# A change to a kernel

A Trainium2 kernel in raw Bass. Each change is traced through the code before it is run; then its result is given, and at the end why.

## The inputs

From the reference program:

~~~python
kernel_name = 'mk_gnn_ffn_d1_gnn_r8_70e40d'
~~~

The reference program's inputs, by name, type and shape:

~~~text
x: float32 [6250, 256]
src: int32 [206250]
dst: int32 [206250]
edge_type_8: int32 [206250]
L0_gnn_weight: float32 [8, 256, 256]
L0_gnn_h_bias: float32 [256]
L0_gnn_loop_weight: float32 [256, 256]
L0_ffn_attention_mask: float32 [8, 1, 1, 512]
L0_ffn_wr: float32 [256, 1]
L0_ffn_br: float32 [1]
L0_ffn_w1: float32 [256, 1024]
L0_ffn_b1: float32 [1024]
L0_ffn_w2: float32 [1024, 256]
L0_ffn_b2: float32 [256]
~~~

## The kernel

This version passes the check below. Parts that the changes do not touch are left out, as marked.

~~~python
import concourse.bass as bass
from concourse import mybir
from contextlib import ExitStack
P = 128
F32 = mybir.dt.float32
BF16 = mybir.dt.bfloat16
I32 = mybir.dt.int32
ALU = mybir.AluOpType
ACT = mybir.ActivationFunctionType
AX = mybir.AxisListType
def gnn_ffn_program(nc, x, src, dst, edge_type, rel_w, h_bias, loop_w, wr, br, w1, b1, w2, b2, out):
    N, D = x.shape
    E = src.shape[0]
    R = rel_w.shape[0]
    H = w1.shape[1]
    KC = D // P
    HC = H // P
    NB = -(-N // P)
    LAST = N - (NB - 1) * P
    CH = 7
    NCH = NB // CH
    J = 4
    GP = 2
    EP = 128
    GE = J * EP
    WHOLE_PAIR = J * P
    PAIRS_FULL = E // WHOLE_PAIR
    SLOTS = 4
    RD = 3
    RING = RD * SLOTS
    NG_FULL = E // GE
    ROUNDS = -(-(-(-E // GE)) // SLOTS)
    PEEL = (ROUNDS - 1) % RD + 1
    NG = ROUNDS * SLOTS
    NGT = NG + SLOTS
    CONSTS = 7
    GT = 4
    W = P // R
    KR = KC * R
    OPEN = P + W
    PIPE = 2
    STEPS = ROUNDS + NB + PIPE + 1
    FIELD = 64
    DRAIN = PIPE + 1
    SELECTED = max(1, int(0.5 * N)) - 1
    SCALE = 0.7071067811865476
    EPS = 1e-5
    FFN_STEPS = 7
    BANK = 512
    assert NB == NCH * CH and NCH % 2 == 1 and NGT <= GT * P and W * R == P and NB < FIELD
    ctx = ExitStack()
    with ctx:
        def sb(name, shape, dt=F32):
            return ctx.enter_context(nc.sbuf_tensor(name, shape, dt))
        def sem(name):
            return ctx.enter_context(nc.semaphore(name))
        table = nc.dram_tensor("normed_table", [NB * P, D], F32).ap()
        table_chunks = table.rearrange("(c v p) d -> c p v d", p=P, v=CH)
        residual = nc.dram_tensor("residual", [NB * P, D], F32).ap()
# ... lines 60 to 72 left out
        def edge_area(k):
            return flat[:, k * GT * GE:(k + 1) * GT * GE]
        src_s, type_s, dst_s = (edge_area(k).bitcast(I32).rearrange("p (t e) -> p t e", t=GT) for k in range(3))
        src_f, key_s = (edge_area(k).rearrange("p (t e) -> p t e", t=GT) for k in (3, 4))
        def row_area(k, dt=F32):
            a = flat[0:1, k * GP * BANK:(k + 1) * GP * BANK]
            return (a if dt is F32 else a.bitcast(dt)).rearrange("p (h g) -> p h g", h=GP)
        gmin_i, block_i = row_area(0, I32), row_area(1, I32)
        offset_i, parity_i = row_area(2, I32), row_area(3, I32)
        block_f, lowest, highest = row_area(4), row_area(5), row_area(10)
        goal, steps_one, steps_goal, highest_goal, entered = (
            flat[0:1, 11 * GP * BANK + k * BANK // 2:11 * GP * BANK + k * BANK // 2 + n]
            for k, n in enumerate((STEPS, STEPS, STEPS, STEPS, STEPS + 3)))
        ring_rows = messages[:, :, :].rearrange("p s (v d) -> p (s v) d", d=D)
        closed_rows = closed[:, :, :].rearrange("p k n -> p (k n)").rearrange("p (v d) -> p v d", d=D)
        chunk_rows = [ring_rows[:, c * CH:(c + 1) * CH, :] for c in range(NCH - 1)] + [closed_rows[:, 0:CH, :]]
        loop_sb = sb("loop_sb", [P, KC, D])
        normed_x = sb("normed_x", [P, D])
        normed_x_t = sb("normed_x_t", [P, KC, P])
        x_block = sb("x_block", [P, D])
        resid = sb("resid", [P, D])
        position = sb("position", [1, NG], I32)
        round_code = sb("round_code", [1, STEPS], I32)
        many_left_i = sb("many_left_i", [1, 1], I32)
        flag_i = sb("flag_i", [1, 1], I32)
        regular = sb("regular", [P, 1])
        bad = sb("bad", [P, 1])
        violations = sb("violations", [1, 1])
        normed = sb("normed", [P, D])
        normed_t = sb("normed_t", [P, KC, P])
        x1 = sb("x1", [P, D])
        stats = sb("stats", [P, 6])
# ... lines 105 to 109 left out
        one = sb("one", [P, 1])
        ident = sb("ident", [P, P])
        iota0 = sb("iota0", [P, P])
        part = sb("part", [P, 1])
# ... lines 114 to 121 left out
        def areas(of):
            at = [0]
            def take(n, dt=F32):
                a = of[:, at[0]:at[0] + n]
                at[0] += n
                return a if dt is F32 else a.bitcast(dt)
            return take
# ... lines 129 to 142 left out
        before = rt(P)
# ... lines 144 to 148 left out
        banks = [ctx.enter_context(nc.psum_tensor(f"bank{i}", [P, BANK], F32)) for i in range(8)]
# ... lines 150 to 171 left out
        loop_turned = sem("loop_turned")
        loop_t_ready = sem("loop_t_ready")
# ... lines 174 to 192 left out
        agg_taken = sem("agg_taken")
# ... lines 194 to 199 left out
        ffn_turned = sem("ffn_turned")
        ffn_norm_t = sem("ffn_norm_t")
        ffn_up = sem("ffn_up")
        ffn_gelu = sem("ffn_gelu")
        ffn_down = sem("ffn_down")
        ffn_done = sem("ffn_done")
        general_in = sem("general_in")
        general_pads = sem("general_pads")
# ... lines 208 to 212 left out
        general_message = sem("general_message")
        general_shift = sem("general_shift")
        general_onehot = sem("general_onehot")
        general_summed = sem("general_summed")
        general_added = sem("general_added")
        pick_step = sem("pick_step")
        counts_in = sem("counts_in")
        counts_out = sem("counts_out")
        output_ready = sem("output_ready")
        written = sem("written")
        def phases(eng, i):
            at = slice(i, i + 1) if isinstance(i, int) else bass.ds(i, 1)
            code = eng.value_load(round_code[0:1, at], min_val=0, max_val=8 * FIELD - 1)
            bits = [(code >> (FIELD.bit_length() - 1 + n)) & 1 for n in range(3)]
            leaving = code & (FIELD - 1)
            following = leaving + bits[2]
            entering = following + bits[1]
            return bits, [b.with_bounds(min_val=0, max_val=NB - 1) for b in (entering, following, leaving)], entering + bits[0]
        block = ctx.enter_context(nc.Block())
        @block.sync
        def _(sp):
            full_tiles = NG_FULL // P
            rest = NG_FULL - full_tiles * P
            sp.wait_ge(pads_set, 3)
            for a, to in ((dst, dst_s), (src, src_s), (edge_type, type_s)):
                sp.dma_start(to[:, 0:full_tiles, :], a[0:full_tiles * P * GE].rearrange("(t p e) -> p t e", p=P, e=GE)).then_inc(edges_in, 16)
                sp.dma_start(to[0:rest, full_tiles, :], a[full_tiles * P * GE:NG_FULL * GE].rearrange("(p e) -> p e", e=GE)).then_inc(edges_in, 16)
                sp.dma_start(to[rest:rest + 1, full_tiles, 0:E - NG_FULL * GE],
                             a[NG_FULL * GE:E].rearrange("(p e) -> p e", p=1)).then_inc(edges_in, 16)
            sp.dma_start(loop_sb[:, :, :], loop_w.rearrange("(k p) o -> p k o", p=P)).then_inc(loop_in, 16)
            def store(c):
                sp.wait_ge(norm_ready, c + 1)
                sp.dma_start(table_chunks[c], chunk_rows[c]).then_inc(stored, 16)
# ... lines 246 to 264 left out
            sp.wait_ge(stored, 16 * NCH)
            sp.dma_start(normed_x[:, :], table_blocks[0]).then_inc(normed_x_in, 16)
            sp.dma_start(x_block[:, :], x_blocks[0]).then_inc(x_block_in, 16)
            def next_block(b, rows, of):
                sp.wait_ge(loop_turned, b)
                sp.dma_start(normed_x[:, :], table_blocks[b]).then_inc(normed_x_in, 16)
                sp.wait_ge(agg_taken, b + 1)
                sp.dma_start(x_block[0:rows, :], of).then_inc(x_block_in, 16)
            def keep_residual(b):
                sp.wait_ge(resid_ready, b + 1)
                sp.dma_start(residual_blocks[b], resid[:, :]).then_inc(resid_stored, 16)
                sp.wait_ge(resid_stored, 16 * b + 16)
                sp.sem_inc(resid_free, 1)
# ... lines 278 to 283 left out
            for u in range(SLOTS):
                sp.wait_ge(pair_summed[u], ROUNDS)
            sp.wait_ge(agg_ready, NB + 1)
            for c in range(NCH):
# ... lines 288 to 296 left out
        def _(pool):
# ... lines 298 to 308 left out
            pool.dma_start(closed_rows[0:LAST, CH - 1, :], x[(NB - 1) * P:N, :]).then_inc(x_last_in, 16)
            nc.gpsimd.memset(ident[:, :], 0.0).then_inc(node_pad_set, 1)
            nc.gpsimd.memset(eps[:, :], EPS).then_inc(consts, 1)
            nc.gpsimd.memset(zero[:, :], 0.0).then_inc(consts, 1)
# ... lines 313 to 324 left out
            def gather(g):
                if g >= RING:
                    pool.wait_ge(pair_summed[g % SLOTS], (g - RING) // SLOTS + 1)
                for j in range(J):
                    pool.indirect_dma_start(messages[0:EP, g % RING, j * D:(j + 1) * D], None, table,
                                            bass.IndirectOffsetOnAxis(ap=gather_rows[0:EP, g, j:j + 1], axis=0)).then_inc(gathered[g % RING], 16)
# ... lines 331 to 337 left out
            def general_load(g, whole):
                for to, a in ((edge_src, src), (edge_type_i, edge_type), (edge_dst, dst)):
                    for first, n, parts in (((0, J, P),) if whole else ((0, (E - g * WHOLE_PAIR) // P, P),
                                                                       ((E - g * WHOLE_PAIR) // P, 1, (E - g * WHOLE_PAIR) % P))):
                        if n == 0 or parts == 0:
                            continue
                        piece = a[0:PAIRS_FULL * WHOLE_PAIR].rearrange("(g j p) -> g p j", p=P, j=J)[g] if whole else \
                            a[g * WHOLE_PAIR + first * P:g * WHOLE_PAIR + first * P + n * parts].rearrange("(j p) -> p j", p=parts)
                        pool.dma_start(to[0:parts, first:first + n], piece,
                                       allow_slow_non_contiguous=True).then_inc(general_in, 16)
            def general_gather():
                for j in range(J):
                    pool.indirect_dma_start(general_rows_sb[:, j * D:(j + 1) * D], None, table,
                                            bass.IndirectOffsetOnAxis(ap=edge_src[:, j:j + 1], axis=0),
                                            bounds_check=last_row).then_inc(general_rows, 16)
# ... lines 353 to 373 left out
        def _(act):
            for s in (ffn_norm_t, ffn_gelu, slot_cleared):
                act.sem_inc(s, 1)
            def deviate_chunk(c):
                act.wait_ge(norm_step, 2 * CH * (c + 1))
                nc.scalar.activation(chunk_deviation[:, c, :], chunk_moments[:, c, :, 1], ACT.Sqrt, bias=eps[:, 0:1]).then_inc(norm_deviation, 1)
            def norm_chunk(c):
                act.wait_ge(norm_scaled, 2 * c + 2)
                act.sem_inc(wait_carrier, 1)
                for v in range(CH):
                    last = nc.scalar.activation(chunk_rows[c][:, v, :], chunk_rows[c][:, v, :], ACT.Identity,
                                                bias=chunk_shift[:, c, v:v + 1], scale=chunk_rstd[:, c, v:v + 1])
                last.then_inc(norm_ready, 1)
            def take_tables(kind):
                for n in range(kind * GT, (kind + 1) * GT):
                    k, t = n // GT, n % GT
                    to = (gather_rows, keys)[k]
                    width = min(P, NGT - t * P)
                    act.wait_ge(slab_turned, n + 1)
                    nc.scalar.activation(to[0:EP, t * P:t * P + width, :].rearrange("p g j -> p j g"),
                                         banks[n % 2][0:EP, :].rearrange("p (j g) -> p j g", j=J)[:, :, 0:width],
                                         ACT.Copy).then_inc(slab_taken, 1)
            act.wait_ge(consts, CONSTS)
            deviate_chunk(0)
            for c in range(NCH):
# ... lines 399 to 401 left out
                if c == 1:
                    act.wait_ge(edges_in, 16 * 9)
                    nc.scalar.activation(src_f, src_s, ACT.Copy).then_inc(src_f_ready, 1)
                if c == 3:
                    take_tables(0)
            take_tables(1)
            def close(b):
                slot = (b & 1) * OPEN
                act.wait_ge(carried, b + 1)
                act.wait_ge(agg_ready, b + 1)
                act.sem_inc(wait_carrier, 1)
                nc.scalar.activation(closed[:, :, :], sums[:, :, bass.ds(slot, P)], ACT.Copy).then_inc(closed_ready, 1)
                act.wait_ge(loop_turned, b + 1)
                nc.scalar.activation(normed_x_t[:, :, :].rearrange("p k n -> p (k n)"), banks[4][:, 0:D],
                                     ACT.Copy).then_inc(loop_t_ready, 1)
                act.wait_ge(closed_ready, b + 1)
                act.sem_inc(wait_carrier, 1)
                nc.scalar.activation(sums[:, :, bass.ds(slot, OPEN)], zero[:, 0:1].unsqueeze(1).broadcast_to([P, KR, OPEN]),
                                     ACT.Copy).then_inc(slot_cleared, 1)
            def ffn_deviate_and_turn(b):
                act.wait_ge(ffn_step, FFN_STEPS * b + 3)
                nc.scalar.activation(deviation[:, :], moments[:, 1:2], ACT.Sqrt, bias=eps[:, 0:1]).then_inc(ffn_deviation, 1)
                act.wait_ge(ffn_turned, b + 2)
                act.wait_ge(ffn_up, b + 1)
                nc.scalar.activation(normed_t[:, :, :].rearrange("p k n -> p (k n)"), banks[4][:, 0:D],
                                     ACT.Copy).then_inc(ffn_norm_t, 1)
            def ffn_activate(b):
                act.wait_ge(ffn_up, b + 2)
                act.wait_ge(ffn_down, b + 1)
                for m in range(HC):
                    last = nc.scalar.activation(hidden[:, m, :], banks[5 + m // 4][:, m % 4 * P:(m % 4 + 1) * P],
                                                ACT.Gelu_apprx_tanh, bias=b1_col[:, m:m + 1])
                last.then_inc(ffn_gelu, 1)
            act.wait_ge(small_in, 16 * 5)
            act.wait_ge(tables_ready, 1)
            nc.scalar.activation(acc[:, :, :], bias_b[:, :].unsqueeze(1).broadcast_to([P, NB, D]), ACT.Copy).then_inc(acc_ready, 1)
            def finish_round(i):
                (enters, follows, _), blocks, _ = phases(act, i)
                with act.If(enters > 0):
                    close(blocks[0])
                with act.If(follows > 0):
                    ffn_deviate_and_turn(blocks[1])
                    ffn_activate(blocks[1])
            with act.Fori(1, ROUNDS) as i:
                finish_round(i)
            for n in range(DRAIN):
                finish_round(ROUNDS + n)
            many_left = act.value_load(many_left_i[0:1, 0:1], min_val=0, max_val=1)
            with act.If(many_left > 0):
                with act.Fori(ROUNDS + DRAIN, STEPS) as i:
                    finish_round(i)
        @block.tensor
        def _(pe):
            for s in (ffn_turned, ffn_up, ffn_down, agg_ready):
                pe.sem_inc(s, 1)
            pe.wait_ge(consts, CONSTS)
            def turn_tables(k):
                slab = (src_f, key_s)[k]
                pe.wait_ge((src_f_ready, keys_flat)[k], 1)
                for t in range(GT):
                    n = k * GT + t
                    if n > 1:
                        pe.wait_ge(slab_taken, n - 1)
                    for j in range(J):
                        last = nc.tensor.transpose(banks[n % 2][0:EP, j * P:(j + 1) * P], slab[:, t, j * EP:(j + 1) * EP], ident[:, :])
                    last.then_inc(slab_turned, 1)
            turn_tables(0)
            pe.wait_ge(keys_flat, 1)
            for h, bank in ((0, 4), (1, 7)):
                for t in range(GT):
                    last = nc.tensor.matmul(banks[bank][0:1, t * P:(t + 1) * P], gmin[:, t, h:h + 1],
                                            ident[:, :], start=True, stop=True)
            last.then_inc(spread, 1)
            turn_tables(1)
            pe.wait_ge(bad_ready, 1)
            pe.wait_ge(slab_taken, 2 * GT)
            nc.tensor.matmul(banks[0][:, 0:1], one_rows, bad[:, :], start=True, stop=True).then_inc(bad_total, 1)
            pe.wait_ge(tables_ready, 1)
            def general_pair(g):
                for j in range(J):
# ... lines 482 to 484 left out
                    for k in range(KC):
                        last = nc.tensor.transpose(banks[5][:, k * P:(k + 1) * P],
                                                   general_rows_sb[:, j * D + k * P:j * D + (k + 1) * P], ident[:, :])
                    last.then_inc(general_turned, 1)
                    pe.wait_ge(general_t, n + 1)
                    for q in range(4):
                        for k in range(KC):
                            last = nc.tensor.matmul(banks[q][:, :], normed_t[:, k, :], rel_sb[:, k, q * BANK:(q + 1) * BANK],
                                                    start=(k == 0), stop=(k == KC - 1))
                    last.then_inc(general_products, 1)
                pe.wait_ge(general_message, J * g + J + 1)
                pe.sem_inc(wait_carrier, 1)
                with pe.Fori(0, NB) as b:
                    n = g * NB + b
                    pe.wait_ge(general_onehot, n + 1)
                    for j in range(J):
                        last = nc.tensor.matmul(banks[4][:, 0:D], onehot[:, SLOTS - 1, j, :], general_messages[:, j * D:(j + 1) * D],
                                                start=(j == 0), stop=(j == J - 1))
                    last.then_inc(general_summed, 1)
            flag = pe.value_load(flag_i[0:1, 0:1], min_val=0, max_val=1)
            with pe.If(flag > 0):
                pe.wait_ge(rel_in, 16 * KC)
                with pe.Fori(0, PAIRS_FULL + 1) as g:
                    general_pair(g)
            def sum_pair(i, u, turn, use):
                slot = turn * SLOTS + u
                pe.wait_ge(onehot_ready[u // 2], i + 1)
                pe.wait_ge(gathered[slot], 16 * J * (use + 1))
                if not isinstance(i, int) or i > 0:
                    pe.wait_ge(sum_taken[u], 2 * i)
                for h in range(GP):
                    for k in range(KC):
                        for e in range(J // GP):
                            j = h * (J // GP) + e
                            last = nc.tensor.matmul(banks[u][:, h * D + k * P:h * D + (k + 1) * P],
                                                    messages[0:EP, slot, j * D + k * P:j * D + (k + 1) * P], onehot[0:EP, u, j, :],
                                                    start=(e == 0), stop=(e == J // GP - 1))
                last.then_inc(pair_summed[u], 1)
            def loop_turn(b):
                pe.wait_ge(normed_x_in, 16 * b + 16)
                pe.wait_ge(agg_taken, b + 1)
                for k in range(KC):
                    last = nc.tensor.transpose(banks[4][:, k * P:(k + 1) * P], normed_x[:, k * P:(k + 1) * P], ident[:, :])
                last.then_inc(loop_turned, 1)
            def relation_products(b):
                pe.wait_ge(closed_ready, b + 1)
                pe.wait_ge(loop_t_ready, b + 1)
                pe.wait_ge(ffn_norm_t, b + 1)
                for n in range(KR):
                    k, r = n // R, n % R
                    last = nc.tensor.matmul(banks[4][:, 0:D], closed[:, n, :], rel_sb[:, k, r * D:(r + 1) * D],
                                            start=(n == 0), stop=False)
                for k in range(KC):
                    last = nc.tensor.matmul(banks[4][:, 0:D], normed_x_t[:, k, :], loop_sb[:, k, :],
                                            start=False, stop=(k == KC - 1))
                last.then_inc(agg_ready, 1)
            def ffn_turn(b):
                pe.wait_ge(ffn_norm, b + 1)
                pe.wait_ge(ffn_norm_t, b + 1)
                for k in range(KC):
                    last = nc.tensor.transpose(banks[4][:, k * P:(k + 1) * P], normed[:, k * P:(k + 1) * P], ident[:, :])
                last.then_inc(ffn_turned, 1)
            def ffn_first(b):
                pe.wait_ge(ffn_norm_t, b + 2)
                pe.wait_ge(ffn_gelu, b + 1)
                for m in range(HC):
                    for k in range(KC):
                        last = nc.tensor.matmul(banks[5 + m // 4][:, m % 4 * P:(m % 4 + 1) * P],
                                                w1_sb[:, k, m * P:(m + 1) * P], normed_t[:, k, :],
                                                start=(k == 0), stop=(k == KC - 1))
                last.then_inc(ffn_up, 1)
            def ffn_second(b):
                pe.wait_ge(ffn_gelu, b + 2)
                pe.wait_ge(ffn_done, 2 * b + 1)
                for m in range(HC):
                    last = nc.tensor.matmul(banks[7][:, 0:D], hidden[:, m, :], w2_sb[:, m, :],
                                            start=(m == 0), stop=(m == HC - 1))
                last.then_inc(ffn_down, 1)
            def tensor_round(i, sum_one):
                (enters, follows, leaves), blocks, _ = phases(pe, i)
                sum_one(0)
                with pe.If(leaves > 0):
                    ffn_second(blocks[2])
                sum_one(1)
                with pe.If(enters > 0):
                    loop_turn(blocks[0])
                sum_one(2)
                with pe.If(follows > 0):
                    ffn_turn(blocks[1])
                sum_one(3)
                with pe.If(follows > 0):
                    ffn_first(blocks[1])
                with pe.If(enters > 0):
                    relation_products(blocks[0])
            for u in range(SLOTS):
                sum_pair(0, u, 0, 0)
            pe.wait_ge(rel_in, 16 * KC)
            pe.wait_ge(ffn_w_in, 32)
            pe.wait_ge(loop_in, 16)
            for i in range(1, PEEL):
                tensor_round(i, lambda u: sum_pair(i, u, i % RD, i // RD))
            with pe.Fori(0, (ROUNDS - PEEL) // RD) as m:
                for v in range(RD):
                    tensor_round(RD * m + PEEL + v, lambda u: sum_pair(RD * m + PEEL + v, u, (PEEL + v) % RD, m + (PEEL + v) // RD))
            for n in range(DRAIN):
                tensor_round(ROUNDS + n, lambda u: None)
            many_left = pe.value_load(many_left_i[0:1, 0:1], min_val=0, max_val=1)
            with pe.If(many_left > 0):
                with pe.Fori(ROUNDS + DRAIN, STEPS) as i:
                    tensor_round(i, lambda u: None)
            for r in range(8):
                pe.wait_ge(counts_in, r + 1)
                nc.tensor.matmul(banks[0][:, 0:15], one_rows, pick_counts[:, :], start=True, stop=True).then_inc(counts_out, 1)
            pe.wait_ge(counts_in, 9)
            nc.tensor.matmul(banks[0][:, 0:1], one_rows, above_count[:, :], start=True, stop=True)
            nc.tensor.matmul(banks[1][:, 0:NB], one_rows, tied[:, :], start=True, stop=True)
            nc.tensor.matmul(banks[2][:, 0:NB], before[:, :], tied[:, :], start=True, stop=True).then_inc(counts_out, 1)
        @block.vector
        def _(dve):
            V = nc.vector
            count = {}
            for s in (agg_taken, ffn_done, resid_free):
                dve.sem_inc(s, 1)
            def link(s, ins):
                count[s.name] = count.get(s.name, 0) + 1
                ins.then_inc(s, 1)
                dve.wait_ge(s, count[s.name])
            def moments_of(c):
                for v in range(CH):
                    V.bn_stats(chunk_stats[:, c, v, :], chunk_rows[c][:, v, :]).then_inc(norm_step, 1)
                dve.wait_ge(norm_step, 2 * CH * c + CH)
                dve.sem_inc(wait_carrier, 1)
                for v in range(CH):
                    V.bn_aggr(chunk_moments[:, c, v, :], chunk_stats[:, c, v, :]).then_inc(norm_step, 1)
            def factors_of(c):
                dve.wait_ge(norm_deviation, c + 1)
                V.reciprocal(chunk_rstd[:, c, :], chunk_deviation[:, c, :]).then_inc(norm_scaled, 1)
                dve.wait_ge(norm_scaled, 2 * c + 1)
                V.scalar_tensor_tensor(chunk_shift[:, c, :], chunk_moments[:, c, :, 0], -1.0, chunk_rstd[:, c, :], ALU.mult, ALU.mult).then_inc(norm_scaled, 1)
            def index(ins):
                link(index_step, ins)
            def row(ins):
                link(row_step, ins)
            def index_stage():
# ... lines 629 to 634 left out
                whole = GP * (GT - 1)
                index(V.tensor_reduce(first[:, 0:whole], dst_g[:, 0:whole, :], AX.X, ALU.min))
                index(V.tensor_reduce(first[:, whole:], key_g[:, whole:, :], AX.X, ALU.min))
                index(V.tensor_reduce(span, dst_g, AX.X, ALU.max))
                index(V.tensor_scalar_min(first, first, float(N - 1)))
                index(V.tensor_tensor(span, span, first, ALU.subtract))
                index(V.tensor_tensor(key_g, dst_g, first.unsqueeze(2).broadcast_to([P, GT * GP, GE // GP]), ALU.subtract))
                V.scalar_tensor_tensor(key_g, type_g, float(W), key_g, ALU.mult, ALU.add).then_inc(keys_flat, 1)
                index(V.tensor_scalar(span, span, float(W), None, ALU.is_ge))
                index(V.tensor_reduce(bad[:, :], span, AX.X, ALU.add))
            def window_stage():
# ... lines 646 to 651 left out
                row(V.tensor_scalar(offset_i, gmin_i, P - 1, None, ALU.bitwise_and))
                row(V.tensor_scalar(block_i, gmin_i, P.bit_length() - 1, None, ALU.logical_shift_right))
                row(V.tensor_scalar(parity_i, block_i, 1, None, ALU.bitwise_and))
                row(V.scalar_tensor_tensor(offset_i, parity_i, float(OPEN), offset_i, ALU.mult, ALU.add))
                row(V.scalar_tensor_tensor(position[:, :], offset_i[:, 1, 0:NG], 512.0, offset_i[:, 0, 0:NG], ALU.mult, ALU.add))
                row(V.tensor_copy(block_f, block_i))
            def order_stage():
                row(V.memset(goal, float(NB)))
                row(V.tensor_copy(goal[:, 0:ROUNDS], block_f[:, 0, 0:NG].rearrange("p (i u) -> p i u", u=SLOTS)[:, :, 1]))
                row(V.memset(goal[:, 0:1], 0.0))
                row(V.memset(steps_one, 1.0))
                row(V.memset(steps_goal, 0.0))
                row(V.tensor_tensor_scan(highest_goal, goal, steps_goal, 0.0, ALU.max, ALU.max))
                row(V.memset(entered[:, 0:3], 0.0))
                row(V.tensor_tensor_scan(entered[:, 3:3 + STEPS], steps_one, highest_goal, 0.0, ALU.add, ALU.min))
                e = [entered[:, n:n + STEPS] for n in range(4)]
                row(V.tensor_scalar(steps_goal, e[2], float(FIELD), None, ALU.mult))
                row(V.scalar_tensor_tensor(steps_goal, e[3], float(FIELD), steps_goal, ALU.mult, ALU.add))
                row(V.scalar_tensor_tensor(steps_goal, e[1], float(2 * FIELD), steps_goal, ALU.mult, ALU.add))
                row(V.scalar_tensor_tensor(round_code[:, :], e[0], float(1 - 4 * FIELD), steps_goal, ALU.mult, ALU.add))
                row(V.tensor_scalar(many_left_i[:, :], entered[:, 3 + ROUNDS + DRAIN - 3:3 + ROUNDS + DRAIN - 2], float(NB), None, ALU.is_lt))
                by_round = [a[:, 0, 0:NG].rearrange("p (i u) -> p i u", u=SLOTS) for a in (lowest, highest)]
                past, now = (entered[:, 2 + n:2 + n + ROUNDS].unsqueeze(2) for n in range(2))
                row(V.tensor_copy(by_round[0][:, :, 0:1], past))
                row(V.tensor_copy(by_round[0][:, :, 1:4], now.broadcast_to([1, ROUNDS, 3])))
                row(V.tensor_scalar(by_round[1][:, :, 0:2], past.broadcast_to([1, ROUNDS, 2]), 1.0, None, ALU.add))
                row(V.tensor_scalar(by_round[1][:, :, 2:4], now.broadcast_to([1, ROUNDS, 2]), 1.0, None, ALU.add))
                for h in range(GP):
                    of_groups = block_f[:, h, 0:NG]
                    row(V.tensor_tensor(lowest[:, 1, 0:NG], lowest[:, 0, 0:NG], of_groups, ALU.is_gt))
                    row(V.tensor_tensor(highest[:, 1, 0:NG], of_groups, highest[:, 0, 0:NG], ALU.is_gt))
                    row(V.tensor_tensor(lowest[:, 1, 0:NG], lowest[:, 1, 0:NG], highest[:, 1, 0:NG], ALU.add))
                    row(V.tensor_reduce(violations[:, :], lowest[:, 1, 0:NG], AX.X, ALU.add))
                    row(V.tensor_tensor(bad[0:1, :], bad[0:1, :], violations[:, :], ALU.add))
                dve.sem_inc(bad_ready, 1)
            def load_moments(c):
                if c < NCH - 1:
                    dve.wait_ge(x_in[c], 16)
                else:
                    dve.wait_ge(x_last_in, 32)
                moments_of(c)
# ... lines 693 to 702 left out
            row(V.tensor_scalar(regular[:, :], banks[0][:, 0:1], 0.0, None, ALU.is_equal))
            row(V.tensor_scalar(flag_i[:, :], regular[0:1, :], -1.0, 1.0, ALU.mult, ALU.add))
            dve.sem_inc(tables_ready, 1)
            def build(i, half):
                at = slice(SLOTS * i + 2 * half, SLOTS * i + 2 * half + 2) if isinstance(i, int) else \
                    bass.ds(SLOTS * i + 2 * half, 2)
                V.tensor_tensor(onehot[0:EP, 2 * half:2 * half + 2, :, :].rearrange("p u j c -> p (u j) c"),
                                iota0[0:EP, :].unsqueeze(1).broadcast_to([EP, 2 * J, P]),
                                keys[0:EP, at, :].rearrange("p g j -> p (g j)").unsqueeze(2).broadcast_to([EP, 2 * J, P]),
                                ALU.is_equal).then_inc(onehot_ready[half], 1)
# ... lines 713 to 716 left out
            with dve.If(flag > 0):
# ... lines 718 to 720 left out
                def general_pair(g):
# ... lines 722 to 725 left out
                    for j in range(J):
                        n = J * g + j
                        V.tensor_scalar(of_relation[:, :], iota0[:, 0:R], edge_type_f[:, j:j + 1], None, ALU.is_equal).then_inc(general_cast, 1)
                        dve.wait_ge(general_turned, n + 1)
                        V.tensor_copy(normed_t[:, :, :].rearrange("p k n -> p (k n)"), banks[5][:, 0:D]).then_inc(general_t, 1)
                        dve.wait_ge(general_products, n + 1)
                        for r in range(R):
# ... lines 733 to 743 left out
                    with dve.Fori(0, NB) as b:
# ... lines 745 to 749 left out
                        for j in range(J):
                            last = V.tensor_scalar(onehot[:, SLOTS - 1, j, :], iota0[:, :], shifted[:, j:j + 1], None, ALU.is_equal)
                        last.then_inc(general_onehot, 1)
                        dve.wait_ge(general_summed, n + 1)
                        V.scalar_tensor_tensor(acc[:, b, :], banks[4][:, 0:D], SCALE, acc[:, b, :],
                                               ALU.mult, ALU.add).then_inc(general_added, 1)
                with dve.Fori(0, PAIRS_FULL + 1) as g:
                    general_pair(g)
                dve.wait_ge(general_added, (PAIRS_FULL + 1) * NB + 1)
            def add_pair(i, u):
# ... lines 760 to 775 left out
                for h in range(GP):
                    if h:
                        dve.wait_ge(sum_taken[u], 2 * i + 1)
                    V.scalar_tensor_tensor(sums[:, :, bass.ds(to[h], W)],
                                           banks[u][:, h * D:(h + 1) * D].rearrange("p (n m) -> p n m", m=W),
                                           regular[:, 0:1], sums[:, :, bass.ds(to[h], W)],
                                           ALU.mult, ALU.add).then_inc(sum_taken[u], 1)
            def carry(b, all_added):
                slot = (b & 1) * OPEN
                for s, n in all_added:
                    dve.wait_ge(s, n)
                dve.wait_ge(slot_cleared, b + 1)
                V.tensor_tensor(sums[:, :, bass.ds(OPEN - slot, W)], sums[:, :, bass.ds(slot + P, W)],
                                sums[:, :, bass.ds(OPEN - slot, W)], ALU.add).then_inc(carried, 1)
                dve.wait_ge(carried, b + 1)
                dve.sem_inc(wait_carrier, 1)
            def step(b, n, ins):
                ins.then_inc(ffn_step, 1)
                dve.wait_ge(ffn_step, FFN_STEPS * b + n)
            def ffn_enter(b):
                dve.wait_ge(agg_ready, b + 2)
                dve.wait_ge(x_block_in, 16 * b + 16)
                V.scalar_tensor_tensor(x1[:, :], banks[4][:, 0:D], SCALE, x_block[:, :], ALU.mult, ALU.add).then_inc(agg_taken, 1)
                dve.wait_ge(agg_taken, b + 2)
                step(b, 1, V.tensor_tensor(x1[:, :], x1[:, :], acc[:, b, :], ALU.add))
                V.bn_stats(stats[:, :], x1[:, :]).then_inc(ffn_step, 1)
                dve.wait_ge(ffn_step, FFN_STEPS * b + 2)
                dve.sem_inc(wait_carrier, 1)
                step(b, 3, V.bn_aggr(moments[:, :], stats[:, :]))
                dve.wait_ge(ffn_deviation, b + 1)
                step(b, 4, V.reciprocal(rstd[:, 0:1], deviation[:, :]))
                dve.wait_ge(ffn_turned, b + 1)
                V.tensor_scalar(normed[:, :], x1[:, :], moments[:, 0:1], rstd[:, 0:1],
                                ALU.subtract, ALU.mult).then_inc(ffn_norm, 1)
                dve.wait_ge(ffn_norm, b + 1)
                dve.wait_ge(resid_free, b + 1)
                V.tensor_tensor(resid[:, :], x1[:, :], normed[:, :], ALU.add).then_inc(resid_ready, 1)
                dve.wait_ge(resid_ready, b + 1)
                dve.sem_inc(ffn_step, 1)
                V.tensor_tensor_reduce(out=x1[:, :], in0=normed[:, :], in1=wr_b[:, :], scale=1.0, scalar=0.0,
                                       op0=ALU.mult, op1=ALU.add, accum_out=w_block[:, 0:1]).then_inc(ffn_step, 1)
                dve.wait_ge(ffn_step, FFN_STEPS * b + 6)
                V.tensor_scalar(w_all[:, bass.ds(b, 1)], w_block[:, 0:1], br_b[:, 0:1], None, ALU.add).then_inc(ffn_step, 1)
            def ffn_leave(b):
                dve.wait_ge(ffn_step, FFN_STEPS * b + 7)
                dve.wait_ge(ffn_down, b + 2)
                V.tensor_tensor(acc[:, b, :], banks[7][:, 0:D], b2_b[:, :], ALU.add).then_inc(ffn_done, 1)
                dve.wait_ge(ffn_done, 2 * b + 2)
                V.tensor_scalar(acc[:, b, :], acc[:, b, :], w_all[:, bass.ds(b, 1)],
                                None, ALU.mult).then_inc(ffn_done, 1)
            def finish_round(i, add_one, all_added, wait_cleared):
                (enters, follows, leaves), blocks, entered_after = phases(dve, i)
                add_one(0)
                with dve.If(enters > 0):
                    carry(blocks[0], all_added)
                with dve.If(follows > 0):
                    ffn_enter(blocks[1])
                add_one(1)
                with dve.If(leaves > 0):
                    ffn_leave(blocks[2])
                if wait_cleared:
                    dve.wait_ge(slot_cleared, entered_after + 1)
                    dve.sem_inc(wait_carrier, 1)
                add_one(2)
                add_one(3)
            def routing_constants():
                link(pick_step, V.tensor_scalar(before[:, :], iota0[:, :], part[:, 0:1], None, ALU.is_gt))
                link(pick_step, V.memset(zeros[:, :], 0.0))
                link(pick_step, V.tensor_scalar(real[:, :], part[:, :], float(LAST), None, ALU.is_lt))
                link(pick_step, V.tensor_scalar(pad_key[:, :], real[:, :], 40000.0, -40000.0, ALU.mult, ALU.add))
                link(pick_step, V.tensor_scalar(digits[:, :], iota0[:, 0:15], 1.0, None, ALU.add))
                link(pick_step, V.memset(tie_base[:, 0:1], 0.0))
                link(pick_step, V.memset(floor_[:, :], -32768.0))
# ... lines 849 to 851 left out
            dve.wait_ge(acc_ready, 1)
            with dve.Fori(1, ROUNDS) as i:
                finish_round(i, lambda u: add_pair(i, u), ((sum_taken[0], 2 * (i + 1)),), True)
            for n in range(DRAIN):
                finish_round(ROUNDS + n, lambda u: None, ((sum_taken[SLOTS - 1], 2 * ROUNDS),), False)
                if n == 0:
                    routing_constants()
            many_left = dve.value_load(many_left_i[0:1, 0:1], min_val=0, max_val=1)
            with dve.If(many_left > 0):
                with dve.Fori(ROUNDS + DRAIN, STEPS) as i:
                    finish_round(i, lambda u: None, ((sum_taken[SLOTS - 1], 2 * ROUNDS),), False)
            dve.wait_ge(ffn_done, 2 * NB + 1)
            w_bits = w_all[:, :].bitcast(I32)
            link(pick_step, V.tensor_scalar(sign_i[:, :], w_bits, 31, 0x7FFFFFFF, ALU.arith_shift_right, ALU.bitwise_and))
# ... lines 866 to 871 left out
            def radix_round(r, keys, shift):
                link(pick_step, V.tensor_scalar(candidates[:, :], digits[:, :], float(1 << shift), floor_[:, 0:1], ALU.mult, ALU.add))
                link(pick_step, V.tensor_tensor(compared[:, :, :], keys.unsqueeze(1).broadcast_to([P, 15, NB]),
                                                candidates[:, :].unsqueeze(2).broadcast_to([P, 15, NB]), ALU.is_ge))
                V.tensor_reduce(pick_counts[:, :], compared[:, :, :], AX.X, ALU.add).then_inc(counts_in, 1)
                dve.wait_ge(counts_out, r + 1)
                link(pick_step, V.tensor_scalar(reached[:, :], banks[0][:, 0:15], float(SELECTED), None, ALU.is_ge))
                link(pick_step, V.tensor_reduce(passed[:, :], reached[:, :], AX.X, ALU.add))
                link(pick_step, V.scalar_tensor_tensor(floor_[:, :], passed[:, :], float(1 << shift), floor_[:, :], ALU.mult, ALU.add))
# ... lines 881 to 902 left out
            for b in range(NB):
# ... lines 904 to 906 left out
                V.scalar_tensor_tensor(acc[:, b, :], acc[:, b, :], keep[:, b:b + 1], chunk_rows[c][:, v, :],
                                       ALU.mult, ALU.add).then_inc(output_ready, 1)
_NAMES = ["x", "src", "dst", "edge_type_8", "L0_gnn_weight", "L0_gnn_h_bias", "L0_gnn_loop_weight",
          "L0_ffn_wr", "L0_ffn_br", "L0_ffn_w1", "L0_ffn_b1", "L0_ffn_w2", "L0_ffn_b2"]
def kernel(**inputs):
# ... lines 912 to 917 left out
    for name in _NAMES:
        a = _np.ascontiguousarray(inputs[name])
        arrays[f"in_{name}"] = a
        args.append(nc.dram_tensor(f"in_{name}", a.shape, _mybir.dt.from_np(a.dtype), kind="ExternalInput").ap())
    shape = _np.shape(inputs["x"])
    args.append(nc.dram_tensor("node_out", shape, _mybir.dt.float32, kind="ExternalOutput").ap())
# ... lines 924 to 927 left out
~~~

## The check

Each version is built for the chip and then run in the instruction-level simulator with its race detector on. The run must end, and the outputs must be finite and agree with the reference within bounds. A version can fail by a data race, a semaphore race, a deadlock, NaN or inf, wrong values, a read of memory that it has not written, or a refusal by the build. The simulator fills memory that was never written with NaN and refuses most reads of bytes that still belong to an earlier tile.

## Change 1, to the kernel above

~~~diff
--- before.py
+++ after.py
@@ -38,7 +38,7 @@
     W = P // R
     KR = KC * R
     OPEN = P + W
-    PIPE = 2
+    PIPE = 3
     STEPS = ROUNDS + NB + PIPE + 1
     FIELD = 64
     DRAIN = PIPE + 1
@@ -82,7 +82,7 @@
         block_f, lowest, highest = row_area(4), row_area(5), row_area(10)
         goal, steps_one, steps_goal, highest_goal, entered = (
             flat[0:1, 11 * GP * BANK + k * BANK // 2:11 * GP * BANK + k * BANK // 2 + n]
-            for k, n in enumerate((STEPS, STEPS, STEPS, STEPS, STEPS + 3)))
+            for k, n in enumerate((STEPS, STEPS, STEPS, STEPS, STEPS + PIPE + 1)))
         ring_rows = messages[:, :, :].rearrange("p s (v d) -> p (s v) d", d=D)
         closed_rows = closed[:, :, :].rearrange("p k n -> p (k n)").rearrange("p (v d) -> p v d", d=D)
         chunk_rows = [ring_rows[:, c * CH:(c + 1) * CH, :] for c in range(NCH - 1)] + [closed_rows[:, 0:CH, :]]
@@ -222,12 +222,13 @@
         written = sem("written")
         def phases(eng, i):
             at = slice(i, i + 1) if isinstance(i, int) else bass.ds(i, 1)
-            code = eng.value_load(round_code[0:1, at], min_val=0, max_val=8 * FIELD - 1)
-            bits = [(code >> (FIELD.bit_length() - 1 + n)) & 1 for n in range(3)]
+            code = eng.value_load(round_code[0:1, at], min_val=0, max_val=16 * FIELD - 1)
+            bits = [(code >> (FIELD.bit_length() - 1 + n)) & 1 for n in range(PIPE + 1)]
             leaving = code & (FIELD - 1)
-            following = leaving + bits[2]
+            rising = leaving + bits[3]
+            following = rising + bits[2]
             entering = following + bits[1]
-            return bits, [b.with_bounds(min_val=0, max_val=NB - 1) for b in (entering, following, leaving)], entering + bits[0]
+            return bits, [b.with_bounds(min_val=0, max_val=NB - 1) for b in (entering, following, rising, leaving)], entering + bits[0]
         block = ctx.enter_context(nc.Block())
         @block.sync
         def _(sp):
@@ -411,13 +412,13 @@
                 act.wait_ge(agg_ready, b + 1)
                 act.sem_inc(wait_carrier, 1)
                 nc.scalar.activation(closed[:, :, :], sums[:, :, bass.ds(slot, P)], ACT.Copy).then_inc(closed_ready, 1)
-                act.wait_ge(loop_turned, b + 1)
-                nc.scalar.activation(normed_x_t[:, :, :].rearrange("p k n -> p (k n)"), banks[4][:, 0:D],
-                                     ACT.Copy).then_inc(loop_t_ready, 1)
                 act.wait_ge(closed_ready, b + 1)
                 act.sem_inc(wait_carrier, 1)
                 nc.scalar.activation(sums[:, :, bass.ds(slot, OPEN)], zero[:, 0:1].unsqueeze(1).broadcast_to([P, KR, OPEN]),
                                      ACT.Copy).then_inc(slot_cleared, 1)
+                act.wait_ge(loop_turned, b + 1)
+                nc.scalar.activation(normed_x_t[:, :, :].rearrange("p k n -> p (k n)"), banks[7][:, 0:D],
+                                     ACT.Copy).then_inc(loop_t_ready, 1)
             def ffn_deviate_and_turn(b):
                 act.wait_ge(ffn_step, FFN_STEPS * b + 3)
                 nc.scalar.activation(deviation[:, :], moments[:, 1:2], ACT.Sqrt, bias=eps[:, 0:1]).then_inc(ffn_deviation, 1)
@@ -436,12 +437,13 @@
             act.wait_ge(tables_ready, 1)
             nc.scalar.activation(acc[:, :, :], bias_b[:, :].unsqueeze(1).broadcast_to([P, NB, D]), ACT.Copy).then_inc(acc_ready, 1)
             def finish_round(i):
-                (enters, follows, _), blocks, _ = phases(act, i)
+                (enters, follows, rises, _), blocks, _ = phases(act, i)
                 with act.If(enters > 0):
                     close(blocks[0])
+                with act.If(rises > 0):
+                    ffn_activate(blocks[2])
                 with act.If(follows > 0):
                     ffn_deviate_and_turn(blocks[1])
-                    ffn_activate(blocks[1])
             with act.Fori(1, ROUNDS) as i:
                 finish_round(i)
             for n in range(DRAIN):
@@ -520,15 +522,16 @@
                                                     messages[0:EP, slot, j * D + k * P:j * D + (k + 1) * P], onehot[0:EP, u, j, :],
                                                     start=(e == 0), stop=(e == J // GP - 1))
                 last.then_inc(pair_summed[u], 1)
-            def loop_turn(b):
+            def loop_turn(b, left):
                 pe.wait_ge(normed_x_in, 16 * b + 16)
-                pe.wait_ge(agg_taken, b + 1)
+                pe.wait_ge(ffn_done, 2 * left + 1)
                 for k in range(KC):
-                    last = nc.tensor.transpose(banks[4][:, k * P:(k + 1) * P], normed_x[:, k * P:(k + 1) * P], ident[:, :])
+                    last = nc.tensor.transpose(banks[7][:, k * P:(k + 1) * P], normed_x[:, k * P:(k + 1) * P], ident[:, :])
                 last.then_inc(loop_turned, 1)
             def relation_products(b):
                 pe.wait_ge(closed_ready, b + 1)
                 pe.wait_ge(loop_t_ready, b + 1)
+                pe.wait_ge(agg_taken, b + 1)
                 pe.wait_ge(ffn_norm_t, b + 1)
                 for n in range(KR):
                     k, r = n // R, n % R
@@ -561,19 +564,19 @@
                                             start=(m == 0), stop=(m == HC - 1))
                 last.then_inc(ffn_down, 1)
             def tensor_round(i, sum_one):
-                (enters, follows, leaves), blocks, _ = phases(pe, i)
+                (enters, follows, rises, leaves), blocks, _ = phases(pe, i)
                 sum_one(0)
                 with pe.If(leaves > 0):
-                    ffn_second(blocks[2])
+                    ffn_second(blocks[3])
                 sum_one(1)
+                with pe.If(rises > 0):
+                    ffn_first(blocks[2])
+                sum_one(2)
                 with pe.If(enters > 0):
-                    loop_turn(blocks[0])
-                sum_one(2)
+                    loop_turn(blocks[0], blocks[2])
+                sum_one(3)
                 with pe.If(follows > 0):
                     ffn_turn(blocks[1])
-                sum_one(3)
-                with pe.If(follows > 0):
-                    ffn_first(blocks[1])
                 with pe.If(enters > 0):
                     relation_products(blocks[0])
             for u in range(SLOTS):
@@ -662,16 +665,17 @@
                 row(V.memset(steps_one, 1.0))
                 row(V.memset(steps_goal, 0.0))
                 row(V.tensor_tensor_scan(highest_goal, goal, steps_goal, 0.0, ALU.max, ALU.max))
-                row(V.memset(entered[:, 0:3], 0.0))
-                row(V.tensor_tensor_scan(entered[:, 3:3 + STEPS], steps_one, highest_goal, 0.0, ALU.add, ALU.min))
-                e = [entered[:, n:n + STEPS] for n in range(4)]
-                row(V.tensor_scalar(steps_goal, e[2], float(FIELD), None, ALU.mult))
-                row(V.scalar_tensor_tensor(steps_goal, e[3], float(FIELD), steps_goal, ALU.mult, ALU.add))
-                row(V.scalar_tensor_tensor(steps_goal, e[1], float(2 * FIELD), steps_goal, ALU.mult, ALU.add))
-                row(V.scalar_tensor_tensor(round_code[:, :], e[0], float(1 - 4 * FIELD), steps_goal, ALU.mult, ALU.add))
-                row(V.tensor_scalar(many_left_i[:, :], entered[:, 3 + ROUNDS + DRAIN - 3:3 + ROUNDS + DRAIN - 2], float(NB), None, ALU.is_lt))
+                row(V.memset(entered[:, 0:PIPE + 1], 0.0))
+                row(V.tensor_tensor_scan(entered[:, PIPE + 1:PIPE + 1 + STEPS], steps_one, highest_goal, 0.0, ALU.add, ALU.min))
+                e = [entered[:, n:n + STEPS] for n in range(PIPE + 2)]
+                row(V.tensor_scalar(steps_goal, e[3], float(FIELD), None, ALU.mult))
+                row(V.scalar_tensor_tensor(steps_goal, e[4], float(FIELD), steps_goal, ALU.mult, ALU.add))
+                row(V.scalar_tensor_tensor(steps_goal, e[2], float(2 * FIELD), steps_goal, ALU.mult, ALU.add))
+                row(V.scalar_tensor_tensor(steps_goal, e[1], float(4 * FIELD), steps_goal, ALU.mult, ALU.add))
+                row(V.scalar_tensor_tensor(round_code[:, :], e[0], float(1 - 8 * FIELD), steps_goal, ALU.mult, ALU.add))
+                row(V.tensor_scalar(many_left_i[:, :], entered[:, PIPE + 1 + ROUNDS:PIPE + 2 + ROUNDS], float(NB), None, ALU.is_lt))
                 by_round = [a[:, 0, 0:NG].rearrange("p (i u) -> p i u", u=SLOTS) for a in (lowest, highest)]
-                past, now = (entered[:, 2 + n:2 + n + ROUNDS].unsqueeze(2) for n in range(2))
+                past, now = (entered[:, PIPE + n:PIPE + n + ROUNDS].unsqueeze(2) for n in range(2))
                 row(V.tensor_copy(by_round[0][:, :, 0:1], past))
                 row(V.tensor_copy(by_round[0][:, :, 1:4], now.broadcast_to([1, ROUNDS, 3])))
                 row(V.tensor_scalar(by_round[1][:, :, 0:2], past.broadcast_to([1, ROUNDS, 2]), 1.0, None, ALU.add))
@@ -824,7 +828,7 @@
                 V.tensor_scalar(acc[:, b, :], acc[:, b, :], w_all[:, bass.ds(b, 1)],
                                 None, ALU.mult).then_inc(ffn_done, 1)
             def finish_round(i, add_one, all_added, wait_cleared):
-                (enters, follows, leaves), blocks, entered_after = phases(dve, i)
+                (enters, follows, _, leaves), blocks, entered_after = phases(dve, i)
                 add_one(0)
                 with dve.If(enters > 0):
                     carry(blocks[0], all_added)
@@ -832,7 +836,7 @@
                     ffn_enter(blocks[1])
                 add_one(1)
                 with dve.If(leaves > 0):
-                    ffn_leave(blocks[2])
+                    ffn_leave(blocks[3])
                 if wait_cleared:
                     dve.wait_ge(slot_cleared, entered_after + 1)
                     dve.sem_inc(wait_carrier, 1)
~~~

### Trace

1. The diff, hunk by hunk.
 - `PIPE` 2→3, so `STEPS` gains 1 and `DRAIN` becomes 4.
 - `entered` is `STEPS + PIPE + 1` long, inside `flat[0:1, ...]`.
 - `phases`: four bits, and blocks (entering, following, rising, leaving).
 - ACT `close`: the clear of `sums` goes before the `loop_turned` wait; the copy reads bank 7.
 - ACT round: enter, rise (`ffn_activate`), follow.
 - PE `loop_turn`: bank 7, waits `ffn_done` instead of `agg_taken`; `relation_products` gains the `agg_taken` wait.
 - PE round: leave, rise (`ffn_first`), enter (`loop_turn`), follow (`ffn_turn`), `relation_products`.
 - `order_stage`: new coefficients and offsets.
 - DVE: leave uses `blocks[3]`.

2. Sizes. `rel_sb` is used in four slices of 512 and `GP*D` fills one bank, so D=256, KC=2, R=8, W=16. `ring_rows` has 12·4=48 rows and holds (NCH-1)·7 of them. NCH=7 gives 42, which fits; 9 would give 56. The scratch area needs at least 11·1024+4·256=12288 elements, so NB=49 is consistent if it lies over `acc` (49·256=12544); the line that defines `flat` is left out. `take_tables` needs a positive width at t=3, so NGT>384. With NGT≤512, ROUNDS is 96 to 127. `STEPS` ≤ 127+49+4=180, and `entered` ≤ 184 < 256, so it stays in its own field.

3. Is the code decoded correctly? With e[n][i]=entered[i+n], the coefficients are e4:64, e3:64, e2:128, e1:256, e0:1-512. Hence code = e0 + 64(e4-e3) + 128(e3-e2) + 256(e2-e1) + 512(e1-e0). The shifts are 6..9 and the maximum is 1023. Leaving=e0, rising=e1, following=e2, entering=e3, after=e4. The chain is exact in fp32. `past` and `now` start at 3 and 4, one before and at the scan's first result, as 2 and 3 did.

4. Does the tail finish? `many_left` tests entered[4+ROUNDS], the count after step ROUNDS. A block entering there leaves at ROUNDS+3, the last drain step. In the worst case the 49th block enters at ROUNDS+48 and leaves at ROUNDS+51, below STEPS=ROUNDS+53.

5. Bank 7. `ffn_second(b)` writes it, `ffn_leave` reads it and raises `ffn_done`. `loop_turn` waits for `2*left+1` with left=e1, the count of blocks left including this round. After e1 blocks `ffn_done` is 1+2·e1, so all reads are over. In the other direction, `relation_products` waits `loop_t_ready` b+1, the ACT read, before the next round's `ffn_second`. The early `spread` rows in bank 7 precede `tables_ready`, which PE awaits. No bank conflict appears.

6. Bank 4. `relation_products(b)` waits `agg_taken` b+1 (DVE read of b-1) and `ffn_norm_t` b+1 (ACT read of the turn of b-1). `ffn_turn(b-1)` waits `ffn_norm`, which comes after `agg_taken` on DVE. `loop_turn` no longer writes here, so its dropped wait is not missed.

7. `normed_t`, `hidden`, banks 5 and 6. ACT overwrites `normed_t` for b after `ffn_up` b+1, meaning `ffn_first(b-1)`; PE issues that no later than the same round, before `ffn_turn(b)`. `ffn_first(b)` waits `ffn_norm_t` b+2 and `ffn_gelu` b+1. `hidden` is rewritten after `ffn_down` b+1, and `ffn_second(b-1)` is first in that round. `normed_x_t` is rewritten after `loop_turned` b+1, behind `relation_products(b-1)` in PE program order; the Trainium skill states that matmuls complete in order.

8. The clear moved earlier in `close`: it still waits `closed_ready` b+1, the copy out of the same slot. DVE's `slot_cleared` waits only come true sooner.

9. Can the new wait close a cycle? Take a round i with enter, follow and leave all set. DVE order: `carry`, `ffn_enter`, add 1, `ffn_leave`. `ffn_enter` waits `ffn_deviation`. ACT issues that in the follow part, behind `close`, which waits `act.wait_ge(loop_turned, b + 1)`. PE raises `loop_turned` in `loop_turn`, which first waits `ffn_done` for the block leaving in round i. DVE raises that in `ffn_leave`, behind `ffn_enter`. This is a real cycle: DVE→ACT→PE→DVE. Before the change `loop_turn` waited `agg_taken`, raised ahead of the deviation, so no such cycle stood there.

10. When does that round occur? It needs blocks entered at steps i, i-1 and i-3. With any bit clear it opens: no leave means `ffn_done` already stands at 2·e1+1; no follow means DVE goes straight to `ffn_leave`; no enter means ACT reaches the deviation directly.

11. Entry steps by hand. `goal[i]` is the block of the first edge of group 4i+1, edge 2048i+512. ROUNDS of at least 96 for 49 blocks gives about two rounds or more per block. If a block holds about 4096 edges, count k is reached at ceil(2k-0.25)=2k. First trips: entries 2, 4, 6, follow at 3, rise at 4, leave at 5. Round 4 has enter and rise, round 5 follow and leave. In the middle, entry 50 finds the block of 48 rising, the block of 46 already out (leave at 49). At the end, with 98 rounds, entries are 96 and 98=ROUNDS, with leaves at 99 and 101. Enter and follow never meet.

12. Could the spacing shrink to 1 after a 2? A boundary more than 512 edges late moves an entry to an odd step; a run of such late entries that returns to time gives i-3, i-1, i and hangs. So does unsorted `dst`, where a large rest enters one per step from ROUNDS on. The 16-node window per half group and the round checks in `order_stage` point to sorted, even `dst`. The drawn edge counts are not printed.

13. SP. `next_block` waits `loop_turned` b, then `agg_taken` b+1. Both are raised as before relative to the loads. The SP loop lines are left out.

14. Forecast. Arithmetic, banks and buffers close. The riskiest new item is the `ffn_done` wait in `loop_turn`, which closes a three-engine cycle only where entries fall at i-3, i-1 and i. The regular two-round spacing that the sizes imply avoids it, and the new stage split suits exactly that spacing. A pass is somewhat more likely; the alternative is a hang.

Verdict before the run: it passes the check (chance of passing: 60 in 100).

### Result

The version passed the check. It also gave the right result on a Trainium2 chip.

## Why change 1 passed

A near version failed with a data race:

~~~text
PsumBankConflict: PSUM bank conflict (core 0): DVE READ(bank7) and the earlier PE WRITE(bank7) both use PSUM bank 7, partitions 0-31, and nothing orders them: the earlier instruction is PE instruction #301 and engine DVE is only synchronized with PE instructions through #283.
Prior Instruction I-6975 :  PE Matmult out=[dt.float32@bank7_set+384:[[512, 128], [1, 128]]] in=[dt.float32@ident_set:[[128, 128], [1, 128]], dt.float32@normed_set+128:[[256, 128], [1, 128]]] start_tensor_calc=True stop_tensor_calc=True is_transpose=True tile_size=(128, 128) tile_position=(0, 0)  update:S[ffn_turned]++1
[cut]
~~~

From that version to this one (the hunks that bear on the fault; one other is left out):

~~~diff
--- before.py
+++ after.py
@@ -418,5 +418,5 @@
                                      ACT.Copy).then_inc(slot_cleared, 1)
                 act.wait_ge(loop_turned, b + 1)
-                nc.scalar.activation(normed_x_t[:, :, :].rearrange("p k n -> p (k n)"), banks[4][:, D:2 * D],
+                nc.scalar.activation(normed_x_t[:, :, :].rearrange("p k n -> p (k n)"), banks[7][:, 0:D],
                                      ACT.Copy).then_inc(loop_t_ready, 1)
             def ffn_deviate_and_turn(b):
@@ -425,5 +425,5 @@
                 act.wait_ge(ffn_turned, b + 2)
                 act.wait_ge(ffn_up, b + 1)
-                nc.scalar.activation(normed_t[:, :, :].rearrange("p k n -> p (k n)"), banks[7][:, D:2 * D],
+                nc.scalar.activation(normed_t[:, :, :].rearrange("p k n -> p (k n)"), banks[4][:, 0:D],
                                      ACT.Copy).then_inc(ffn_norm_t, 1)
             def ffn_activate(b):
@@ -523,9 +523,9 @@
                                                     start=(e == 0), stop=(e == J // GP - 1))
                 last.then_inc(pair_summed[u], 1)
-            def loop_turn(b):
+            def loop_turn(b, left):
                 pe.wait_ge(normed_x_in, 16 * b + 16)
-                pe.wait_ge(loop_t_ready, b)
+                pe.wait_ge(ffn_done, 2 * left + 1)
                 for k in range(KC):
-                    last = nc.tensor.transpose(banks[4][:, D + k * P:D + (k + 1) * P], normed_x[:, k * P:(k + 1) * P], ident[:, :])
+                    last = nc.tensor.transpose(banks[7][:, k * P:(k + 1) * P], normed_x[:, k * P:(k + 1) * P], ident[:, :])
                 last.then_inc(loop_turned, 1)
             def relation_products(b):
@@ -545,5 +546,5 @@
                 pe.wait_ge(ffn_norm_t, b + 1)
                 for k in range(KC):
-                    last = nc.tensor.transpose(banks[7][:, D + k * P:D + (k + 1) * P], normed[:, k * P:(k + 1) * P], ident[:, :])
+                    last = nc.tensor.transpose(banks[4][:, k * P:(k + 1) * P], normed[:, k * P:(k + 1) * P], ident[:, :])
                 last.then_inc(ffn_turned, 1)
             def ffn_first(b):
@@ -573,10 +574,10 @@
                 sum_one(2)
                 with pe.If(enters > 0):
-                    loop_turn(blocks[0])
+                    loop_turn(blocks[0], blocks[2])
                 sum_one(3)
+                with pe.If(follows > 0):
+                    ffn_turn(blocks[1])
                 with pe.If(enters > 0):
                     relation_products(blocks[0])
-                with pe.If(follows > 0):
-                    ffn_turn(blocks[1])
             for u in range(SLOTS):
                 sum_pair(0, u, 0, 0)
~~~

The change makes bank 7 serve both `ffn_second`/`ffn_leave` and the loop transpose. `loop_turn` is safe there because it waits `ffn_done, 2 * left + 1`. With `left` = e1, that value is reached only after the DVE read of bank 7 for every block left so far, this round's included. On the other side, `relation_products` waits `loop_t_ready, b + 1`, so the ACT read is over before PE issues the next round's `ffn_second`. `ffn_turn` stays in bank 4, where `ffn_norm` follows `agg_taken`.

The near version put `ffn_turn` in `banks[7][:, D + k * P:...]`. The named matmult writes bank7+384, which is D + P for k=1, and updates `ffn_turned`. It waited only `ffn_norm` and `ffn_norm_t`. DVE raises `ffn_norm` in `ffn_enter`, ahead of `ffn_leave` in the same round. The message does not print the read; the only DVE read of bank 7 in the printed code is `banks[7][:, 0:D]` in `ffn_leave`. Disjoint columns do not help: the rule, from the message and the Trainium skill's PSUM page, is per bank and 32-partition quadrant. The final version moves that transpose back to bank 4 and gives bank 7's new writer the `ffn_done` wait.

The trace in hindsight. The forecast was right. Step 5 decided it: `2*left+1` orders the DVE reads before `loop_turn`, and `loop_t_ready` orders the ACT read before `ffn_second`. Step 6 covers the transpose that the near version misplaced. 

Step 9's cycle, with enter, follow and leave in one round, is real in the printed code, and the passing version still has it. The result shows only that the checked inputs never completed it. Inputs with entries at i-3, i-1 and i: not run. The scratch area's place over `acc` in step 2 and the edge spacing in steps 11 and 12 rest on left-out lines and an assumption of even, sorted `dst`; step 13 rests on left-out SP lines.

To carry over. When a PSUM bank gets a second use in a pipelined loop, check that its new writer waits on the last reader of the whole bank, whatever the columns, and then follow that new wait through every engine's order in the round for a cycle.
